# A change to a kernel

A Trainium2 kernel in raw Bass. Each change is traced through the code before it is run; then its result is given, and at the end why.

## The inputs

The reference program's inputs, by name, type and shape:

~~~text
x: float32 [32, 256, 256]
ctx_1024: float32 [32, 77, 256]
g_xattn: float32 [2]
g_ffn: float32 [2]
L0_xattn_Wq: float32 [256, 256]
L0_xattn_bq: float32 [256]
L0_xattn_Wkv: float32 [512, 256]
L0_xattn_bkv: float32 [512]
L0_xattn_Wo: float32 [256, 256]
L0_xattn_bo: float32 [256]
L0_ffn_w_freq_real: float32 [256, 256]
L0_ffn_w_freq_imag: float32 [256, 256]
L0_ffn_bias: float32 [256]
L1_xattn_wq: float32 [256, 256]
L1_xattn_wk: float32 [256, 256]
L1_xattn_wv: float32 [256, 256]
L1_xattn_wo: float32 [256, 256]
L1_xattn_rel_bias: float32 [32, 16]
L1_ffn_gate_w: float32 [8, 256]
L1_ffn_w_up: float32 [8, 512, 256]
L1_ffn_w_down: float32 [8, 256, 512]
L1_ffn_expert_bias: float32 [8]
~~~

## The kernel

This version passes the check below. Parts that the changes do not touch are left out, as marked.

~~~python
import math
from contextlib import ExitStack, contextmanager
import numpy as np
import concourse.bass as bass
from concourse import mybir
F32, F32R, BF16 = mybir.dt.float32, mybir.dt.float32r, mybir.dt.bfloat16
U32, I32 = mybir.dt.uint32, mybir.dt.int32
ALU, ACT, AX = mybir.AluOpType, mybir.ActivationFunctionType, mybir.AxisListType
P = 128
B, T, D = 32, 256, 256
S = 77
H, DH = 16, 16
G, HG = 2, 8
NC, NK = T // P, D // P
S0, S1 = 64, S - 64
NJ = HG // 2
MAIN, REST = HG * S0, HG * S1
KEYS = MAIN + REST
VW = DH + 1
GV = HG * VW
E, HID = 8, 512
NH = HID // P
TOK = B * T
PAIRS = B // 2
CAP = TOK + P
IDLE = E * CAP
NT = 2 * TOK // P + E
DEEP = 4
ROW = D + 1
EPS = 1e-5
LINE = T + S - 1
TURNS = ("t0", "a0", "t1", "t2", "a1", "t3")
def buckets(distance):
    nb, most = 16, 128
    rp = np.abs(distance)
    exact = nb // 2
    ratio = np.log(np.maximum(rp, 1).astype(np.float32) / np.float32(exact))
    large = exact + (ratio / np.float32(math.log(most / exact)) * np.float32(nb - exact)).astype(np.int32)
    return (distance > 0) * nb + np.where(rp < exact, rp, np.minimum(large, nb - 1))
def constants():
    p = np.arange(P)
# ... lines 42 to 45 left out
    for g in range(G):
        for h in range(HG):
            expand[g * HG + h, g, h * S0:(h + 1) * S0] = 1
            expand[g * HG + h, g, MAIN + h * S1:MAIN + (h + 1) * S1] = 1
    before = p[:, None] < p[None, :]
    k = np.arange(LINE)
    hot = np.zeros((32, LINE))
    hot[buckets(S - 1 - k), k] = 1
    a = 2 * np.pi * (np.outer(np.arange(D), np.arange(D)) % D) / D
    f = np.float32
    return {
        "c_ident": ident.astype(f), "c_head_of_dim": head_of_dim.astype(f), "c_head_of_rest": head_of_rest.astype(f),
        "c_expand": expand.reshape(H, -1).astype(f), "c_before": before.astype(f), "c_hot": hot.astype(f),
        "c_cos": np.cos(a).astype(f), "c_sin": np.sin(a).astype(f),
    }
WQ0, WK0, WO0, WQ1, WK1, WO1, WF, WV0, WV1 = range(9)
WQ, WK, WO = (WQ0, WQ1), (WK0, WK1), (WO0, WO1)
def build(nc, a, out):
    acc = out
    sorted_rows = nc.dram_tensor("sorted_rows", [IDLE + P, ROW], F32, kind="Internal").ap()
    bias_line = nc.dram_tensor("bias_line", [H, LINE], F32, kind="Internal").ap()
# ... lines 67 to 69 left out
    def sbuf(ctx, name, shape, dt=F32):
        return ctx.enter_context(nc.sbuf_tensor(name, shape, dt))
    with keep:
        sems = {}
        def sem(name):
            if name not in sems:
                sems[name] = keep.enter_context(nc.semaphore(name))
            return sems[name]
        bank = [keep.enter_context(nc.psum_tensor(f"bank{i}", [P, 512], F32)) for i in range(5, 8)]
        sc = keep.enter_context(nc.psum_tensor("scores", [P, 5, 512], F32))
# ... lines 80 to 126 left out
        SP = S + 1
# ... lines 128 to 176 left out
        WEIGHTS = ((WQ0, "wq0_t"), (WK0, "wk0_t"), (WO0, "wo0_t"), (WV0, "wv0_t"),
# ... lines 178 to 180 left out
        fft_vt, wf_full = (rflat[1][:, n * 512:(n + 1) * 512].rearrange("p (k d) -> p k d", k=NK) for n in range(2))
        before_f = x_end[:, 0, 0:P]
        bias_f = pr[0][:].rearrange("p g j t -> p (g j) t")
        bias_rest_f = pr_rest[0][:]
        bias_t_f = pr[1][:].rearrange("p g j t -> p (g j t)").rearrange("p (c g h s) -> p c g h s", c=NC, g=G, h=HG)
        vflat = vb[:].rearrange("p l u n -> p (l u n)")
        expand_raw = vflat[0:H, 0:G * KEYS].rearrange("p (g n) -> p g n", g=G)
        hot_raw = vflat[0:32, 1280:1280 + LINE]
        line_sb = vflat[0:H, 2600:2600 + LINE]
        bias_t_rest_f = vflat[:, 2048:2048 + NC * G * REST].rearrange("p (c g h s) -> p c g h s", c=NC, g=G, h=HG)
        bank_ht = (sc[:, 4], bankC[:])
        SMALL = 16 * 16
        TABLES = 16 * (2 + HG + 4 * NC)
        LINKS = 56
        TOKEN_BANKS = (2, 0, 3, 1)
        def view(t, offset, dims, part0=0, parts=P):
            row = t[:].ap[0][0]
            return bass.AP(t, part0 * row + offset, [[row, parts], *dims])
        sb2 = lambda name, shape, dt=F32: sbuf(part2, name, shape, dt)
        part1.close()
        up_hi = sb2("up_hi", [P, E, NK * HID], F32R)
        up_lo = sb2("up_lo", [P, E, NK * HID], F32R)
        down_hi = sb2("down_hi", [P, E, NH * D], F32R)
        down_lo = sb2("down_lo", [P, E, NH * D], F32R)
        raw = [sb2(f"raw{i}", [P, 1024]) for i in range(4)]
        xe = [sb2(f"xe{i}", [P, ROW]) for i in range(DEEP)]
        ids = [sb2(f"ids{i}", [P, 1], U32) for i in range(DEEP)]
        xt_hi = [sb2(f"xt_hi{i}", [P, NK, P], F32R) for i in range(2)]
        xt_lo = [sb2(f"xt_lo{i}", [P, NK, P], F32R) for i in range(2)]
        relu = [sb2(f"relu{i}", [P, HID]) for i in range(2)]
        h = [sb2(f"h{i}", [P, HID]) for i in range(2)]
        ht_hi = [sb2(f"ht_hi{i}", [P, NH, P], F32R) for i in range(2)]
        ht_lo = [sb2(f"ht_lo{i}", [P, NH, P], F32R) for i in range(2)]
        y = [sb2(f"y{i}", [P, D]) for i in range(DEEP)]
        def passes(hi_a, lo_a, hi_b, lo_b):
            return ((hi_a, hi_b), (lo_a, hi_b), (hi_a, lo_b))
        def cols(t, l, u, g, tile):
            return t[:, l, u, g, tile * P:tile * P + (P if tile < NJ else REST)]
        def carrier(engine):
            engine.sem_inc(sem("carried"), 1)
        def num(t, per, more):
            return t[0] * per + (t[1] * per + more)
        def wait(engine, name, value):
            if not isinstance(value, int) or value > 0:
                engine.wait_ge(sem(name), value)
        def half(do, a, slots):
            def fill(slot):
                for stage, *args in slots.get(slot, ()):
                    do[stage](*args)
            do["queries"](*a)
            fill(1)
            do["by_token"](*a, 0)
            fill(2)
            for n in range(1, 5):
                do["by_token"](*a, n)
            do["join_max"](*a)
            do["queries_low"](*a, 0)
            fill(3)
            do["queries_low"](*a, 1)
            do["turn_max"](*a)
            fill(4)
            do["by_key"](*a, 0)
            do["exp"](*a, 0)
            fill(5)
            do["by_key"](*a, 1)
            fill(6)
            do["exp"](*a, 1)
            do["by_key"](*a, 2)
            do["exp"](*a, 2)
            fill(7)
            do["sums"](*a, 0, 0)
            do["sums"](*a, 0, 1)
            fill(8)
            do["sums"](*a, 1, 0)
            fill(9)
            do["sums"](*a, 1, 1)
            fill(10)
        def steps(*parts):
            return {n: [step for part in parts for step in part.get(n, ())] for n in range(1, 11)}
        def ffn_steps(u, t, more):
            return {1: [("turn", "a0", u, t, False)], 2: [("turn_low", "a0", u, t)], 3: [("output", 0, u, t)], 4: [("norm", 1, u, t)],
                    6: [("turn", "t1", u, t, more)], 7: [("turn_low", "t1", u, t), ("ffn", u, t)], 8: [("norm", 2, u, t)],
                    9: [("turn", "t2", u, t, False), ("turn_low", "t2", u, t)]}
        def router_steps(u, t, more):
            return {1: [("turn", "a1", u, t, False)], 2: [("turn_low", "a1", u, t)], 3: [("output", 1, u, t)], 4: [("norm", 3, u, t)],
                    5: [("turn", "t3", u, t, more)], 6: [("turn_low", "t3", u, t), ("gate", u, t)], 7: [("choose", u, t)],
                    9: [("weights", u, t)], 10: [("places", u, t), ("weigh", u, t), ("send", u, t)]}
        def start_steps(u, t):
            return {5: [("stats0", u, t)], 6: [("norm", 0, u, t)], 7: [("turn", "t0", u, t, False)], 8: [("turn_low", "t0", u, t)]}
        def spread_steps(l, u, t):
            return {4: [("spread", l, u, t, 0)], 5: [("spread", l, u, t, 1), ("spread", l, u, t, 2)], 6: [("spread", l, u, t, 3)]}
        def part1_order(do, fori):
            every = ("queries", "by_token", "join_max", "queries_low", "turn_max", "by_key", "exp", "sums", "turn", "turn_low", "output",
                     "norm", "ffn", "gate", "choose", "weights", "places", "stats0", "spread", "weigh", "send", "split_ctx", "keys", "values",
                     "values_rest", "loads", "load_x", "store_x")
            do = {name: do.get(name, lambda *args: None) for name in every}
            def first_half(t, *more):
                half(do, (0, t, 0), steps(*more, {4: [("values", 1, t)], 6: [("values_rest", 1, t)]}, spread_steps(0, 1, t), start_steps(1, t)))
            def second_half(t, more):
                n = (t[0], t[1] + 1)
                half(do, (1, t, 0), steps(ffn_steps(0, t, False), spread_steps(1, 0, t),
                                          {7: [("split_ctx", 0, n), ("split_ctx", 1, n)]} if more else {}))
            def third_half(t, more):
                n = (t[0], t[1] + 1)
                half(do, (0, t, 1), steps(ffn_steps(1, t, more), spread_steps(1, 1, t), {3: [("keys", 0, n)]} if more else {}))
            def fourth_half(t, more):
                n = (t[0], t[1] + 1)
                extra = (spread_steps(0, 0, n), {3: [("keys", 1, n)], 4: [("values", 0, n)], 6: [("values_rest", 0, n)]},
                         start_steps(0, n)) if more else ()
                half(do, (1, t, 1), steps(router_steps(0, t, more), *extra))
            start = (0, 0)
            do["loads"](start)
            for u in range(2):
                do["load_x"](u, start)
            for u in range(2):
                do["split_ctx"](u, start)
            for l in range(2):
                do["keys"](l, start)
            for n in range(4):
                do["spread"](0, 0, start, n)
            do["values"](0, start)
            do["values_rest"](0, start)
            do["stats0"](0, start)
            do["norm"](0, 0, start)
            do["turn"]("t0", 0, start, False)
            do["turn_low"]("t0", 0, start)
            first_half(start)
            with fori(0, PAIRS - 1) as it:
                t, n = (it, 0), (it, 1)
                do["loads"](n)
                second_half(t, True)
                third_half(t, True)
                do["load_x"](0, n)
                do["store_x"](0, t)
                fourth_half(t, True)
                do["load_x"](1, n)
                do["store_x"](1, t)
                first_half(n, router_steps(1, t, False))
            t = (PAIRS - 1, 0)
            second_half(t, False)
            third_half(t, False)
            do["store_x"](0, t)
            fourth_half(t, False)
            do["store_x"](1, t)
            for slot in router_steps(1, t, False).values():
                for stage, *args in slot:
                    do[stage](*args)
        def in_order(fori, up, x_turn, down, h_turn):
            x_turn(0, 0)
            up(0, 0)
            x_turn(0, 1)
            h_turn(0, 0)
            up(0, 1)
            for j in range(1, DEEP):
                x_turn(0, j + 1)
                down(0, j - 1)
                h_turn(0, j)
                up(0, j + 1)
            with fori(0, NT // DEEP - 2) as k:
                for j in range(DEEP, 2 * DEEP):
                    x_turn(k, j + 1)
                    down(k, j - 1)
                    h_turn(k, j)
                    up(k, j + 1)
            k = NT // DEEP - 2
            for j in range(DEEP, 2 * DEEP):
                if j + 1 < 2 * DEEP:
                    x_turn(k, j + 1)
                down(k, j - 1)
                h_turn(k, j)
                if j + 1 < 2 * DEEP:
                    up(k, j + 1)
            down(k, 2 * DEEP - 1)
        block = keep.enter_context(nc.Block())
        @block.sync
        def _(sp):
            small = [
                (ident[:], a["c_ident"]), (head_of_dim[:], a["c_head_of_dim"]), (head_of_rest[:], a["c_head_of_rest"]),
                (before_f[:], a["c_before"]), (table[:], a["L1_xattn_rel_bias"]),
                (bq[:], a["L0_xattn_bq"].rearrange("(g p) -> p g", p=P)),
                (bk[:, 0, :], a["L0_xattn_bkv"][0:D].rearrange("(g p) -> p g", p=P)),
                (bv_row[:], a["L0_xattn_bkv"][D:2 * D].partition_broadcast(P)),
                (bo_row[:], a["L0_xattn_bo"].partition_broadcast(P)),
                (ffn_row[:], a["L0_ffn_bias"].partition_broadcast(P)),
                (eb_row[:], a["L1_ffn_expert_bias"].partition_broadcast(P)),
                (gates[:, 0:2], a["g_xattn"].partition_broadcast(P)),
                (gates[:, 2:4], a["g_ffn"].partition_broadcast(P)),
                (wg_raw[:], a["w_gate_t"].rearrange("(k p) n -> p k n", p=P)),
                (expand_raw, a["c_expand"].rearrange("p (g n) -> p g n", g=G)), (hot_raw, a["c_hot"]),
            ]
# ... lines 371 to 400 left out
            def loads(t):
                for u in range(2):
                    wait(sp, f"c_hi_ready{u}", num(t, 1, 0))
                    wait(sp, f"c_lo_ready{u}", num(t, 1, 0))
                    sp.dma_start(ctx[u][:], a["ctx_t"][bass.ds(num(t, 2, u), 1), :, :]
                                 .rearrange("b (k p) s -> p (b k) s", p=P)).then_inc(sem(f"ctx_in{u}"), 16)
            def load_x(u, t):
                wait(sp, f"x_added{u}", num(t, 3, 0))
                sp.dma_start(x[u][:], a["x_rows"][bass.ds(num(t, 2 * T, u * T), T), :]
                             .rearrange("(c p) d -> p c d", p=P)).then_inc(sem(f"x_in{u}"), 16)
            def store_x(u, t):
                sp.wait_ge(sem(f"x_added{u}"), num(t, 3, 3))
                sp.dma_start(acc[bass.ds(num(t, 2 * T, u * T), T), :].rearrange("(c p) d -> p c d", p=P), x_end[:])\
                  .then_inc(sem(f"x_out{u}"), 16)
# ... lines 415 to 430 left out
            def load(k, j):
                if j >= DEEP:
                    sp.wait_ge(sem("xe_used"), k * DEEP + (j - DEEP + 1))
                    sp.wait_ge(sem("ids_ready"), k * DEEP + (j - DEEP + 1))
                carrier(sp)
                row = sp.value_load(tile_table[0:1, bass.ds(k * DEEP + j, 1)], min_val=0, max_val=IDLE)
                sp.dma_start(xe[j % DEEP][:], sorted_rows[bass.ds(row, P), :]).then_inc(sem(f"xe_in{j % DEEP}"), 16)
# ... lines 438 to 443 left out
        def _(pool):
# ... lines 445 to 447 left out
            pool.iota(iota_e[:], pattern=[[1, E]], base=0, channel_multiplier=0,
                      allow_small_or_imprecise_dtypes=True).then_inc(sem("consts"), 1)
            pool.iota(first_row[:], pattern=[[CAP, E]], base=0, channel_multiplier=0,
                      allow_small_or_imprecise_dtypes=True).then_inc(sem("consts"), 1)
            pool.iota(run[:], pattern=[[CAP, E]], base=0, channel_multiplier=0,
                      allow_small_or_imprecise_dtypes=True).then_inc(sem("consts"), 1)
            pool.iota(token_id[:], pattern=[[P, NC]], base=0, channel_multiplier=1,
                      allow_small_or_imprecise_dtypes=True).then_inc(sem("consts"), 1)
            pool.iota(tile_table[:, 0:NT], pattern=[[1, NT]], base=0, channel_multiplier=0).then_inc(sem("consts"), 1)
            pool.iota(own_row[:], pattern=[[0, 1]], base=0, channel_multiplier=1,
                      allow_small_or_imprecise_dtypes=True).then_inc(sem("consts"), 1)
            pool.memset(zero_rows[:, 0:D], 0.0).then_inc(sem("zero_ready"), 1)
            pool.iota(zero_rows[:, D:ROW], pattern=[[0, 1]], base=TOK, channel_multiplier=1,
                      allow_small_or_imprecise_dtypes=True).then_inc(sem("zero_ready"), 1)
            pool.wait_ge(sem("bias_t_ready"), 2)
            pool.wait_ge(sem("small_copied"), 5)
# ... lines 464 to 477 left out
            def split_ctx(u, t):
                pool.wait_ge(sem(f"c_hi_ready{u}"), num(t, 1, 1))
                pool.tensor_tensor(c_lo[:, :, u, 0:2 * S0].rearrange("p k (e s) -> p k e s", e=2),
                                  ctx[u][:, :, None, 0:S0].to_broadcast([P, NK, 2, S0]),
                                  c_hi[:, :, u, 0:2 * S0].rearrange("p k (e s) -> p k e s", e=2), ALU.subtract)
                pool.tensor_tensor(c_lo[:, :, u, 2 * S0:].rearrange("p k (h s) -> p k h s", h=HG),
                                  ctx[u][:, :, None, S0:S].to_broadcast([P, NK, HG, S1]),
                                  c_hi[:, :, u, 2 * S0:].rearrange("p k (h s) -> p k h s", h=HG), ALU.subtract)\
                   .then_inc(sem(f"c_lo_ready{u}"), 1)
            def pow_var(s, u, t):
                pool.wait_ge(sem(f"var_ready{u}"), num(t, 4, s + 1))
                pool.tensor_tensor(rstd[u][:], var[u][:], half_power[:], ALU.pow).then_inc(sem(f"rstd_ready{u}"), 1)
            def norm(s, u, t):
                if s < 2:
                    pool.wait_ge(sem(f"xn_ready{u}"), num(t, 4, s + 1))
                    pool.tensor_tensor(x[u][:], x[u][:], (bo_row, ffn_row)[s][:, None, :].to_broadcast([P, NC, D]), ALU.add)\
                        .then_inc(sem(f"x_biased{u}"), 1)
            def spread(l, u, t, n):
# ... lines 496 to 504 left out
                pool.tensor_tensor(to[:, l, u, g, MAIN:KEYS].rearrange("p (h s) -> p h s", h=HG),
                                   k[:, l, g, u, None, S0:S].to_broadcast([P, HG, S1]), mask.to_broadcast([P, HG, S1]), ALU.mult)\
                    .then_inc(sem(f"kb_ready{l}{u}"), 1)
            def send(u, t):
                pool.wait_ge(sem(f"place_ready{u}"), num(t, 1, 1))
                pool.wait_ge(sem(f"routed_ready{u}"), num(t, 1, 1))
                pool.wait_ge(sem(f"id_ready{u}"), num(t, 1, 1))
                carrier(pool)
                for j in range(2):
                    for c in range(NC):
                        pool.indirect_dma_start(
                            out=sorted_rows, out_offset=bass.IndirectOffsetOnAxis(ap=place[u][:, j, c:c + 1], axis=0),
                            in_=routed[u][:, j, c, :], in_offset=None).then_inc(sem(f"scattered{u}"), 16)
            pool.wait_ge(sem("consts"), 9)
            pool.wait_ge(sem("setup_vec"), 1)
            part1_order({
                "split_ctx": split_ctx, "stats0": lambda u, t: pow_var(0, u, t), "output": lambda l, u, t: pow_var(2 * l + 1, u, t),
                "ffn": lambda u, t: pow_var(2, u, t), "norm": norm, "spread": spread, "send": send,
            }, pool.Fori)
            pool.wait_ge(sem("ends_ready"), 1)
# ... lines 525 to 541 left out
        def _(act):
# ... lines 543 to 551 left out
            for w, _name in WEIGHTS:
                scale = gates[:, WO.index(w):WO.index(w) + 1] if w in WO else 1.0
                act.activation(w_hi[:, w], w_raw[w], ACT.Copy, scale=scale).then_inc(sem("w_hi_ready"), 1)
            act.wait_ge(sem("wf_sum"), 1)
# ... lines 556 to 563 left out
            def split_ctx(u, t):
                act.wait_ge(sem(f"ctx_in{u}"), num(t, 16, 16))
                if u == 0:
                    wait(act, "v_done1", num(t, 2, 0))
                act.activation(c_hi[:, :, u, 0:2 * S0].rearrange("p k (e s) -> p k e s", e=2),
                               ctx[u][:, :, None, 0:S0].to_broadcast([P, NK, 2, S0]), ACT.Copy)
                act.activation(c_hi[:, :, u, 2 * S0:].rearrange("p k (h s) -> p k h s", h=HG),
                               ctx[u][:, :, None, S0:S].to_broadcast([P, NK, HG, S1]), ACT.Copy).then_inc(sem(f"c_hi_ready{u}"), 1)
            def keys(l, t):
                act.wait_ge(sem(f"k_done{l}"), num(t, 1, 1))
                for u in range(2):
                    wait(act, f"kb_ready{l}{u}", num(t, 4, 0))
                for g in range(G):
                    last = act.activation(k_hi[:, l, g].rearrange("p u s -> p (u s)"), bankC[:, g * 2 * SP:(g + 1) * 2 * SP],
                                          ACT.Identity, bias=bk[:, l, g:g + 1])
                last.then_inc(sem(f"k_hi_ready{l}"), 1)
            def turn(name, u, t, more):
                act.wait_ge(sem(f"turned{u}"), num(t, len(TURNS), TURNS.index(name) + 1))
                act.activation(t_hi[u][:].rearrange("p k t -> p (k t)"), bankC[:], ACT.Copy).then_inc(sem(f"t_hi_ready{u}"), 1)
            def queries(u, t, l):
                act.wait_ge(sem(f"q_done{u}"), num(t, 2, l + 1))
                for g in range(G):
                    act.activation(q_hi[u][:, g], bankA[:, g * T:(g + 1) * T], ACT.Identity,
                                   bias=bq[:, g:g + 1] if l == 0 else bk[:, 1, g:g + 1]).then_inc(sem(f"q_hi_ready{u}"), 1)
            def turn_max(u, t, l):
                act.wait_ge(sem(f"mt_done{u}"), num(t, 2, l + 1))
                act.activation(neg_mx[u][:], sc[0:H, 0, 0:T], ACT.Copy, scale=-1.0).then_inc(sem(f"neg_mx_ready{u}"), 1)
            def exp(u, t, l, g):
                scale = DH ** -0.5 if l == 0 else 1.0
                if g == 0:
                    wait(act, f"pvc_done{u}", num(t, 2 * NC, l * NC))
                act.wait_ge(sem(f"sc_done{u}"), num(t, 2 * (G + 1), l * (G + 1) + g + 1))
                if g < G:
                    act.activation(pr[u][:, g].rearrange("p j t -> p (j t)"), sc[:, 2 * g:2 * g + 2, :].rearrange("p b n -> p (b n)"),
                                   ACT.Exp, scale=scale).then_inc(sem(f"exp_done{u}"), 1)
                else:
                    act.activation(pr_rest[u][:].rearrange("p g t -> p (g t)"), sc[0:REST, 4, :], ACT.Exp, scale=scale)\
                        .then_inc(sem(f"exp_done{u}"), 1)
            def choose(u, t):
                act.wait_ge(sem(f"z_done{u}"), num(t, 1, 1))
                act.activation(es[u][:].rearrange("p c e -> p (c e)"), bankB[:, 0:NC * E], ACT.Exp, scale=-1.0)\
                    .then_inc(sem(f"es_ready{u}"), 1)
            def weigh(u, t):
                act.wait_ge(sem(f"weight_ready{u}"), num(t, 1, 1))
                wait(act, f"scattered{u}", num(t, 64, 0))
                for j in range(2):
                    for c in range(NC):
                        last = act.activation(routed[u][:, j, c, 0:D], xr[:, c, :], ACT.Copy, scale=weight[u][:, j, c:c + 1])
                last.then_inc(sem(f"routed_ready{u}"), 1)
            part1_order({"split_ctx": split_ctx, "keys": keys, "turn": turn, "queries": queries, "turn_max": turn_max,
                         "exp": exp, "choose": choose, "weigh": weigh}, act.Fori)
            for n in range(2 * E):
                act.wait_ge(sem(f"raw_in{n % 4}"), 16 * (n // 4 + 1))
                act.activation((up_hi, down_hi)[n % 2][:, n // 2], raw[n % 4][:], ACT.Copy).then_inc(sem("part_hi"), 1)
            def xt_part(k, j):
                act.wait_ge(sem("xe_used"), k * DEEP + (j + 1))
                act.activation(xt_hi[j % 2][:].rearrange("p k t -> p (k t)"), sc[:, j % 2, 0:D], ACT.Copy).then_inc(sem("xt_hi_ready"), 1)
            def up_part(k, j):
                act.wait_ge(sem("up_done"), k * DEEP + (j + 1))
                act.activation(relu[j % 2][:], sc[:, 2 + j % 2, :], ACT.Relu).then_inc(sem("relu_ready"), 1)
            def down_part(k, j):
                act.wait_ge(sem("down_done"), k * DEEP + (j + 1))
                if j >= DEEP:
                    act.wait_ge(sem("added"), k * (DEEP * 16) + (j + 1 - DEEP) * 16)
                act.activation(y[j % DEEP][:], (bankA, bankB)[j % 2][:, 0:D], ACT.Copy, scale=gates[:, 3:4]).then_inc(sem("y_ready"), 1)
            def ht_part(k, j):
                act.wait_ge(sem("ht_done"), k * DEEP + (j + 1))
                act.activation(ht_hi[j % 2][:].rearrange("p k t -> p (k t)"), bank_ht[j % 2], ACT.Copy).then_inc(sem("ht_hi_ready"), 1)
            in_order(act.Fori, up_part, xt_part, down_part, ht_part)
        @block.vector
        def _(dve):
            links = [0]
            def link(ins, t=(0, 0)):
                links[0] += 1
                ins.then_inc(sem("dve_link"), 1)
                dve.wait_ge(sem("dve_link"), links[0] if isinstance(t[0], int) else t[0] * LINKS + links[0])
            dve.wait_ge(sem("fft_in"), 64)
            dve.tensor_scalar(fft_neg, fft_in[:, 3], -1.0, None, ALU.mult).then_inc(sem("fft_uv_out"), 1)
# ... lines 642 to 651 left out
            for n, (w, _name) in enumerate(WEIGHTS):
                dve.wait_ge(sem("w_hi_ready"), n + 1)
                scale = gates[:, WO.index(w):WO.index(w) + 1] if w in WO else 1.0
                last = dve.scalar_tensor_tensor(out=w_lo[:, w], in0=w_raw[w], scalar=scale, in1=w_hi[:, w],
                                                op0=ALU.mult, op1=ALU.subtract)
# ... lines 657 to 672 left out
            dve.wait_ge(sem("v_ones"), 16)
            def keys(l, t):
                dve.wait_ge(sem(f"k_hi_ready{l}"), num(t, 1, 1))
                for g in range(G):
                    last = dve.scalar_tensor_tensor(
                        out=k_lo[:, l, g].rearrange("p u s -> p (u s)"), in0=bankC[:, g * 2 * SP:(g + 1) * 2 * SP],
                        scalar=bk[:, l, g:g + 1], in1=k_hi[:, l, g].rearrange("p u s -> p (u s)"), op0=ALU.add, op1=ALU.subtract)
                last.then_inc(sem(f"k_lo_ready{l}"), 1)
            def stats_of(s, u, t):
                rows = x_end if s == 3 else x[u]
                if s == 0:
                    dve.wait_ge(sem(f"x_in{u}"), num(t, 16, 16))
                for c in range(NC):
                    last = dve.bn_stats(stats[u][:, c], rows[:, c])
                link(last, t)
                carrier(dve)
                for c in range(NC):
                    last = dve.bn_aggr(mv[u][:, c], stats[u][:, c])
                link(last, t)
                dve.tensor_scalar(var[u][:], mv[u][:, :, 1], EPS, None, ALU.add).then_inc(sem(f"var_ready{u}"), 1)
            def norm(s, u, t):
                dve.wait_ge(sem(f"rstd_ready{u}"), num(t, 4, s + 1))
                if s == 3:
                    wait(dve, f"routed_ready{1 - u}", num(t, 1, u))
                rows, to = (x_end, xr) if s == 3 else (x[u], xn[u])
                for c in range(NC):
                    last = dve.tensor_scalar(to[:, c], rows[:, c], mv[u][:, c, 0:1], rstd[u][:, c:c + 1], ALU.subtract, ALU.mult)
                last.then_inc(sem(f"xn_ready{u}"), 1)
            def turn_low(name, u, t):
                dve.wait_ge(sem(f"t_hi_ready{u}"), num(t, len(TURNS), TURNS.index(name) + 1))
                dve.tensor_tensor(t_lo[u][:].rearrange("p k t -> p (k t)"), bankC[:],
                                  t_hi[u][:].rearrange("p k t -> p (k t)"), ALU.subtract).then_inc(sem(f"t_lo_ready{u}"), 1)
            def add_x(s, u, t):
                dve.wait_ge(sem(f"o_done{u}"), num(t, 3, s + 1))
                if s < 2:
                    dve.wait_ge(sem(f"x_biased{u}"), num(t, 2, s + 1))
                else:
                    wait(dve, f"x_out{1 - u}", num(t, 16, 16 * u))
                dve.tensor_tensor((x_end if s == 2 else x[u])[:].rearrange("p c d -> p (c d)"), x[u][:].rearrange("p c d -> p (c d)"),
                                  bankB[:], ALU.add).then_inc(sem(f"x_added{u}"), 1)
                dve.wait_ge(sem(f"x_added{u}"), num(t, 3, s + 1))
                stats_of(s + 1, u, t)
            def values(u, t):
                dve.wait_ge(sem(f"v_done{u}"), num(t, 2, 1))
                for l in range(2):
                    for e in range(2):
                        dst = view(vb, (l * 2 + u) * G * NJ * GV + e * VW, [[NJ * GV, G], [GV + 2 * VW, NJ], [1, DH]], e * S0, S0)
                        pat = [[P, G], [2 * DH, NJ], [1, DH]]
                        src = view(bankA, l * D + e * DH, pat, e * S0, S0)
                        if l == 0:
                            last = dve.tensor_tensor(dst, src, view(bv_row, e * DH, pat, e * S0, S0), ALU.add)
                        else:
                            last = dve.tensor_copy(dst, src)
                last.then_inc(sem(f"v_ready{u}"), 1)
            def values_rest(u, t):
                dve.wait_ge(sem(f"v_done{u}"), num(t, 2, 2))
                wait(dve, f"v_ready{1 - u}", num(t, 2, 2 * u))
                link(dve.tensor_tensor(v_tmp[:], bankA[0:REST, 0:D], bv_row[0:REST, :], ALU.add), t)
                for g in range(G):
                    mask = head_of_rest[0:REST, :, None].to_broadcast([REST, HG, DH])
                    dve.tensor_tensor(vr[:, 0, u, g, :, 0:DH], v_tmp[:, g * P:(g + 1) * P].rearrange("p (h d) -> p h d", h=HG), mask, ALU.mult)
                    last = dve.tensor_tensor(vr[:, 1, u, g, :, 0:DH], bankA[0:REST, D + g * P:D + (g + 1) * P].rearrange("p (h d) -> p h d", h=HG), mask, ALU.mult)
                last.then_inc(sem(f"v_ready{u}"), 1)
            def queries_low(u, t, l, g):
                dve.wait_ge(sem(f"q_hi_ready{u}"), num(t, 2 * G, l * G + G))
                dve.scalar_tensor_tensor(
                    out=q_lo[u][:, g], in0=bankA[:, g * T:(g + 1) * T], scalar=bq[:, g:g + 1] if l == 0 else bk[:, 1, g:g + 1],
                    in1=q_hi[u][:, g], op0=ALU.add, op1=ALU.subtract).then_inc(sem(f"q_lo_ready{u}"), 1)
            def by_token(u, t, l, n):
                dve.wait_ge(sem(f"m_done{u}"), num(t, 10, l * 5 + n + 1))
                if n < NC * G:
                    b = TOKEN_BANKS[n]
                    c, g = b // G, b % G
                    dve.tensor_reduce(mx[u][:, c, g * HG:(g + 1) * HG], sc[:, b, :].rearrange("p (h s) -> p h s", h=HG),
                                      AX.X, ALU.max).then_inc(sem(f"m_read{u}"), 1)
                else:
                    dve.tensor_reduce(mx_rest[:].rearrange("p c h -> p (c h)"), sc[:, 4, 0:NC * G * REST].rearrange("p (h s) -> p h s", s=S1),
                                      AX.X, ALU.max).then_inc(sem(f"m_read{u}"), 1)
            def join_max(u, t, l):
                dve.wait_ge(sem(f"m_read{u}"), num(t, 10, l * 5 + 5))
                dve.tensor_tensor(mx[u][:], mx[u][:], mx_rest[:], ALU.max).then_inc(sem(f"mx_ready{u}"), 1)
            def sums(u, t, l, c, g):
                if g == 0:
                    return
                o = sc[:, c, 0:H * VW].rearrange("p (h v) -> p h v", v=VW)
                dve.wait_ge(sem(f"pvc_done{u}"), num(t, 2 * NC, l * NC + c + 1))
                link(dve.reciprocal(rden[:, c], o[:, :, DH]), t)
                dve.tensor_tensor(xn[u][:, c].rearrange("p (h d) -> p h d", d=DH), o[:, :, 0:DH],
                                  rden[:, c, :, None].to_broadcast([P, H, DH]), ALU.mult).then_inc(sem(f"attn_ready{u}"), 1)
            def choose(u, t):
                dve.wait_ge(sem(f"es_ready{u}"), num(t, 1, 1))
                link(dve.tensor_scalar(e1[:], es[u][:], 1.0, None, ALU.add), t)
# ... lines 765 to 773 left out
                link(last, t)
            def weights(u, t):
                link(dve.tensor_copy(top_f[:], top_i[:, :, 0:2]), t)
                for j in range(2):
# ... lines 778 to 791 left out
                link(dve.tensor_scalar(token_id[:], token_id[:], float(T), None, ALU.add), t)
            def places(u, t):
                dve.wait_ge(sem(f"ranks_done{u}"), num(t, 1, 1))
                ranks = bankB
# ... lines 796 to 806 left out
            def loop(start, end):
                before = links[0]
                with dve.Fori(start, end) as it:
                    yield it
                    assert links[0] - before == LINKS, links[0] - before
                links[0] = before + (end - start) * LINKS
            part1_order({
                "keys": keys, "stats0": lambda u, t: stats_of(0, u, t), "norm": norm, "turn_low": turn_low,
                "output": lambda l, u, t: add_x(2 * l, u, t), "ffn": lambda u, t: add_x(1, u, t), "values": values,
                "values_rest": values_rest, "queries_low": queries_low, "by_token": by_token, "join_max": join_max, "sums": sums,
                "choose": choose, "weights": weights, "places": places,
            }, loop)
            after = link
            after(dve.tensor_copy(tile_no[:], tile_table[:, 0:NT]))
            after(dve.tensor_scalar(ends_f[:, 0:E], run[:], own_row[:, 0:1], None, ALU.add))
            after(dve.tensor_scalar(ends_f[:, E:E + 1], own_row[:], float(IDLE), None, ALU.add))
            dve.tensor_copy(ends[:], ends_f[:]).then_inc(sem("ends_ready"), 1)
            after(dve.tensor_tensor(count[:], run[:], first_row[:], ALU.subtract))
            after(dve.tensor_scalar(count_i[:], count[:], float(P - 1), None, ALU.add))
            after(dve.tensor_scalar(tiles_i[:], count_i[:], P.bit_length() - 1, None, ALU.arith_shift_right))
            after(dve.tensor_copy(tiles_f[:], tiles_i[:]))
            after(dve.tensor_copy(until[:, 0:1], tiles_f[:, 0:1]))
# ... lines 829 to 852 left out
            def xt_part(k, j):
                dve.wait_ge(sem("xe_used"), k * DEEP + (j + 1))
                if j >= DEEP:
                    dve.wait_ge(sem("added"), k * (DEEP * 16) + (j + 1 - DEEP) * 16)
                dve.tensor_copy(ids[j % DEEP][:], xe[j % DEEP][:, D:ROW]).then_inc(sem("ids_ready"), 1)
                dve.wait_ge(sem("xt_hi_ready"), k * DEEP + (j + 1))
                dve.tensor_tensor(xt_lo[j % 2][:].rearrange("p k t -> p (k t)"), sc[:, j % 2, 0:D],
                                  xt_hi[j % 2][:].rearrange("p k t -> p (k t)"), ALU.subtract).then_inc(sem("xt_lo_ready"), 1)
            def up_part(k, j):
                dve.wait_ge(sem("relu_ready"), k * DEEP + (j + 1))
                dve.scalar_tensor_tensor(out=h[j % 2][:], in0=sc[:, 2 + j % 2, :], scalar=0.0, in1=relu[j % 2][:], op0=ALU.max, op1=ALU.mult)\
                   .then_inc(sem("h_ready"), 1)
            def ht_part(k, j):
                dve.wait_ge(sem("ht_hi_ready"), k * DEEP + (j + 1))
                dve.tensor_tensor(ht_lo[j % 2][:].rearrange("p k t -> p (k t)"), bank_ht[j % 2],
                                  ht_hi[j % 2][:].rearrange("p k t -> p (k t)"), ALU.subtract).then_inc(sem("ht_lo_ready"), 1)
            in_order(dve.Fori, up_part, xt_part, lambda k, j: None, ht_part)
        @block.tensor
        def _(pe):
            def product(dst, pairs):
                for n, (w, m) in enumerate(pairs):
                    last = pe.matmul(dst, w, m, start=n == 0, stop=n == len(pairs) - 1)
                return last
# ... lines 876 to 889 left out
            last.then_inc(sem("fft_done"), 1)
            def keys(l, t):
                for u in range(2):
                    pe.wait_ge(sem(f"c_hi_ready{u}"), num(t, 1, 1))
                    pe.wait_ge(sem(f"c_lo_ready{u}"), num(t, 1, 1))
                if l == 1:
                    pe.wait_ge(sem("k_lo_ready0"), num(t, 1, 1))
                for g in range(G):
                    part = slice(g * P, (g + 1) * P)
                    last = product(bankC[:, g * 2 * SP:(g + 1) * 2 * SP],
                                   [(w[:, WK[l], k, part], m[:, k, :, S0:S0 + SP]) for k in range(NK)
                                    for w, m in passes(w_hi, w_lo, c_hi, c_lo)])
                last.then_inc(sem(f"k_done{l}"), 1)
            def values(u, t):
                if u == 0:
                    wait(pe, "q_lo_ready1", num(t, 2 * G, 0))
                else:
                    pe.wait_ge(sem("q_lo_ready0"), num(t, 2 * G, G))
                product(bankA[:], [(m[:, k, u, 0:P], w[:, WV0:WV0 + 2, k]) for k in range(NK)
                                   for m, w in passes(c_hi, c_lo, w_hi, w_lo)]).then_inc(sem(f"v_done{u}"), 1)
            def values_rest(u, t):
                pe.wait_ge(sem(f"v_ready{u}"), num(t, 2, 1))
                product(bankA[0:REST], [(m[:, k, u, P:P + REST], w[:, WV0:WV0 + 2, k]) for k in range(NK)
                                        for m, w in passes(c_hi, c_lo, w_hi, w_lo)]).then_inc(sem(f"v_done{u}"), 1)
            def turn(name, u, t, more):
                if name == "t0":
                    pe.wait_ge(sem("k_lo_ready1"), num(t, 1, 1))
# ... lines 917 to 927 left out
            def turned(name, u, t):
                pe.wait_ge(sem(f"t_hi_ready{u}"), num(t, len(TURNS), TURNS.index(name) + 1))
                pe.wait_ge(sem(f"t_lo_ready{u}"), num(t, len(TURNS), TURNS.index(name) + 1))
            def rows_by(name, u, w, t):
                turned(name, u, t)
                for c in range(NC):
                    part = slice(c * P, (c + 1) * P)
                    last = product(bankB[:, c * D:(c + 1) * D],
                                   [(m[:, k, part], n[:, w, k]) for k in range(NK) for m, n in passes(t_hi[u], t_lo[u], w_hi, w_lo)])
                last.then_inc(sem(f"o_done{u}"), 1)
            def output(l, u, t):
                if (u, l) == (0, 0):
                    wait(pe, "place_ready1", num(t, 1, 0))
                if (u, l) == (1, 1):
                    pe.wait_ge(sem("place_ready0"), num(t, 1, 1))
                rows_by(f"a{l}", u, WO[l], t)
            def ffn(u, t):
                rows_by("t1", u, WF, t)
            def queries(u, t, l):
                turned(f"t{2 * l}", u, t)
                if l == 0:
                    pe.wait_ge(sem(f"v_ready{u}"), num(t, 2, 2))
                for g in range(G):
                    part = slice(g * P, (g + 1) * P)
                    last = product(bankA[:, g * T:(g + 1) * T],
                                   [(w[:, WQ[l], k, part], m[:, k]) for k in range(NK) for w, m in passes(w_hi, w_lo, t_hi[u], t_lo[u])])
                last.then_inc(sem(f"q_done{u}"), 1)
# ... lines 955 to 969 left out
            def turn_max(u, t, l):
                pe.wait_ge(sem(f"mx_ready{u}"), num(t, 2, l + 1))
                for c in range(NC):
                    last = pe.transpose(sc[0:H, 0, c * P:(c + 1) * P], mx[u][:, c], ident[:])
                last.then_inc(sem(f"mt_done{u}"), 1)
# ... lines 975 to 988 left out
            def sums(u, t, l, c, g):
                if (c, g) == (0, 0):
                    pe.wait_ge(sem(f"exp_done{u}"), num(t, 2 * (G + 1), (l + 1) * (G + 1)))
                    pe.wait_ge(sem(f"v_ready{u}"), num(t, 2, 2))
                part = slice(c * P, (c + 1) * P)
                first = ((l * 2 + u) * G + g) * NJ * GV
                pairs = [(pr[u][:, g, j, part], vflat[:, first + j * GV:first + (j + 1) * GV]) for j in range(NJ)]
                pairs.append((pr_rest[u][:, g, part], vr[:, l, u, g].rearrange("p h v -> p (h v)")))
                last = product(sc[:, c, g * GV:(g + 1) * GV], pairs)
                if g == G - 1:
                    last.then_inc(sem(f"pvc_done{u}"), 1)
            def gate(u, t):
                turned("t3", u, t)
                for c in range(NC):
                    part = slice(c * P, (c + 1) * P)
                    last = product(bankB[:, c * E:(c + 1) * E],
                                   [(m[:, k, part], n[:, k]) for k in range(NK) for m, n in passes(t_hi[u], t_lo[u], wg_hi, wg_lo)])
                last.then_inc(sem(f"z_done{u}"), 1)
            def places(u, t):
                pe.wait_ge(sem(f"hot_ready{u}"), num(t, 1, 1))
                flat = hot_sum[:].rearrange("p c e -> p (c e)")
                pe.matmul(bankB[:, 0:NC * E], before_b[:], flat, start=True, stop=True)
                pe.matmul(bankB[:, NC * E:2 * NC * E], ones_b[:], flat, start=True, stop=True).then_inc(sem(f"ranks_done{u}"), 1)
            pe.wait_ge(sem("setup_vec"), 1)
            pe.wait_ge(sem("setup_act"), 1)
# ... lines 1014 to 1021 left out
            def expert_of(k, j):
                return pe.value_load(tile_table[0:1, bass.ds(k * DEEP + (j + NT), 1)], min_val=0, max_val=E - 1)
            def x_turn(k, j):
                pe.wait_ge(sem(f"xe_in{j % DEEP}"), k * 16 + (j // DEEP + 1) * 16)
                for n in range(NK):
                    last = pe.transpose(sc[:, j % 2, n * P:(n + 1) * P], xe[j % DEEP][:, n * P:(n + 1) * P], ident[:])
                last.then_inc(sem("xe_used"), 1)
            next_expert = {}
            def up(k, j):
                e = next_expert.pop(j) if j in next_expert else expert_of(k, j)
                pe.wait_ge(sem("xt_hi_ready"), k * DEEP + (j + 1))
                pe.wait_ge(sem("xt_lo_ready"), k * DEEP + (j + 1))
                product(sc[:, 2 + j % 2], [(m[:, n], w.rearrange("p e n -> p (e n)")[:, bass.ds(e * (NK * HID) + n * HID, HID)]) for n in range(NK)
                                           for m, w in passes(xt_hi[j % 2], xt_lo[j % 2], up_hi[:], up_lo[:])]).then_inc(sem("up_done"), 1)
            def h_turn(k, j):
                if j != 2 * DEEP - 1 or not isinstance(k, int):
                    next_expert[j + 1] = expert_of(k, j + 1)
                pe.wait_ge(sem("h_ready"), k * DEEP + (j + 1))
                for n in range(NH):
                    last = pe.transpose(bank_ht[j % 2][:, n * P:(n + 1) * P], h[j % 2][:, n * P:(n + 1) * P], ident[:])
                last.then_inc(sem("ht_done"), 1)
            def down(k, j):
                e = expert_of(k, j)
                pe.wait_ge(sem("ht_hi_ready"), k * DEEP + (j + 1))
                pe.wait_ge(sem("ht_lo_ready"), k * DEEP + (j + 1))
                if j >= 2:
                    pe.wait_ge(sem("y_ready"), k * DEEP + (j - 1))
                product((bankA, bankB)[j % 2][:, 0:D], [(m[:, n], w.rearrange("p e n -> p (e n)")[:, bass.ds(e * (NH * D) + n * D, D)]) for n in range(NH)
                                                        for m, w in passes(ht_hi[j % 2], ht_lo[j % 2], down_hi[:], down_lo[:])]).then_inc(sem("down_done"), 1)
            in_order(pe.Fori, up, x_turn, down, h_turn)
        part2.close()
_CONSTANTS = constants()
def kernel(**inputs):
# ... lines 1055 to 1070 left out
    aps = {k: nc.dram_tensor(k, v.shape, mybir.dt.from_np(v.dtype), kind="ExternalInput").ap() for k, v in arrays.items()}
    out = nc.dram_tensor("out", [TOK + P, D], F32, kind="ExternalOutput").ap()
# ... lines 1073 to 1076 left out
~~~

## The check

Each version is built for the chip and then run in the instruction-level simulator with its race detector on. The run must end, and the outputs must be finite and agree with the reference within bounds. A version can fail by a data race, a semaphore race, a deadlock, NaN or inf, wrong values, a read of memory that it has not written, or a refusal by the build. The simulator fills memory that was never written with NaN and refuses most reads of bytes that still belong to an earlier tile.

## Change 1, to the kernel above

~~~diff
--- before.py
+++ after.py
@@ -223,7 +223,7 @@
         def wait(engine, name, value):
             if not isinstance(value, int) or value > 0:
                 engine.wait_ge(sem(name), value)
-        def half(do, a, slots):
+        def half(do, a, early, slots):
             def fill(slot):
                 for stage, *args in slots.get(slot, ()):
                     do[stage](*args)
@@ -235,8 +235,11 @@
                 do["by_token"](*a, n)
             do["join_max"](*a)
             do["queries_low"](*a, 0)
+            if early:
+                do["queries_low"](*a, 1)
             fill(3)
-            do["queries_low"](*a, 1)
+            if not early:
+                do["queries_low"](*a, 1)
             do["turn_max"](*a)
             fill(4)
             do["by_key"](*a, 0)
@@ -263,10 +266,10 @@
                     9: [("turn", "t2", u, t, False), ("turn_low", "t2", u, t)]}
         def router_steps(u, t, more):
             return {1: [("turn", "a1", u, t, False)], 2: [("turn_low", "a1", u, t)], 3: [("output", 1, u, t)], 4: [("norm", 3, u, t)],
-                    5: [("turn", "t3", u, t, more)], 6: [("turn_low", "t3", u, t), ("gate", u, t)], 7: [("choose", u, t)],
+                    6: [("turn", "t3", u, t, more)], 7: [("turn_low", "t3", u, t), ("gate", u, t)], 8: [("choose", u, t)],
                     9: [("weights", u, t)], 10: [("places", u, t), ("weigh", u, t), ("send", u, t)]}
         def start_steps(u, t):
-            return {5: [("stats0", u, t)], 6: [("norm", 0, u, t)], 7: [("turn", "t0", u, t, False)], 8: [("turn_low", "t0", u, t)]}
+            return {5: [("stats0", u, t)], 7: [("norm", 0, u, t)], 8: [("turn", "t0", u, t, False)], 9: [("turn_low", "t0", u, t)]}
         def spread_steps(l, u, t):
             return {4: [("spread", l, u, t, 0)], 5: [("spread", l, u, t, 1), ("spread", l, u, t, 2)], 6: [("spread", l, u, t, 3)]}
         def part1_order(do, fori):
@@ -275,19 +278,19 @@
                      "values_rest", "loads", "load_x", "store_x")
             do = {name: do.get(name, lambda *args: None) for name in every}
             def first_half(t, *more):
-                half(do, (0, t, 0), steps(*more, {4: [("values", 1, t)], 6: [("values_rest", 1, t)]}, spread_steps(0, 1, t), start_steps(1, t)))
+                half(do, (0, t, 0), True, steps({4: [("values", 1, t)], 6: [("values_rest", 1, t)]}, spread_steps(0, 1, t), start_steps(1, t), *more))
             def second_half(t, more):
                 n = (t[0], t[1] + 1)
-                half(do, (1, t, 0), steps(ffn_steps(0, t, False), spread_steps(1, 0, t),
+                half(do, (1, t, 0), False, steps(ffn_steps(0, t, False), spread_steps(1, 0, t),
                                           {7: [("split_ctx", 0, n), ("split_ctx", 1, n)]} if more else {}))
             def third_half(t, more):
                 n = (t[0], t[1] + 1)
-                half(do, (0, t, 1), steps(ffn_steps(1, t, more), spread_steps(1, 1, t), {3: [("keys", 0, n)]} if more else {}))
+                half(do, (0, t, 1), False, steps(ffn_steps(1, t, more), spread_steps(1, 1, t), {3: [("keys", 0, n)]} if more else {}))
             def fourth_half(t, more):
                 n = (t[0], t[1] + 1)
                 extra = (spread_steps(0, 0, n), {3: [("keys", 1, n)], 4: [("values", 0, n)], 6: [("values_rest", 0, n)]},
                          start_steps(0, n)) if more else ()
-                half(do, (1, t, 1), steps(router_steps(0, t, more), *extra))
+                half(do, (1, t, 1), True, steps(*extra, router_steps(0, t, more)))
             start = (0, 0)
             do["loads"](start)
             for u in range(2):
~~~

### Trace

1. The hunks in order.
 - Hunk 1: `half` takes a flag `early`.
 - Hunk 2: with `early`, `queries_low(*a, 1)` runs before `fill(3)`. It touches bankA, `q_lo[u]` and `q_lo_ready`.
 - Hunk 3: `router_steps` moves `turn t3` from slot 5 to 6, `turn_low`/`gate` from 6 to 7, and `choose` from 7 to 8 (bankC, `t_hi/t_lo`, bankB, `es`). `start_steps` moves `norm 0` to slot 7, `turn t0` to 8 and `turn_low` to 9 (`xn`, bankC).
 - Hunk 4: `first_half` and `fourth_half` pass True and now put the router parts last in each slot. `second_half` and `third_half` pass False and keep their part order.
 - No shape, buffer, semaphore or dtype is new.

2. `queries_low` early. On the vector queue it waits `q_hi_ready{u}` for `l * G + G`, which comes from `queries` at the top of the same half. It reads bankA before `values` overwrites it in slot 4. For `values(1, t)` PE waits `q_lo_ready0 >= 4t+2`; for `values(0, n)` it waits `q_lo_ready1 >= 4(t+1)`. Both increments stand earlier in the half than slot 4, now as before. The move only advances them.

3. Does the count of links change? The stages per loop trip are the same multiset, so `assert links[0] - before == LINKS` still sees 56. The link value in each wait is counted in trace order, so that stays consistent too.

4. Router and start for one `u`: `t_hi[u]`, `t_lo[u]` and `turned{u}`. In `first_half` with u=1 the order is now t3 (slot 6), its low part and `gate` (slot 7), t0 (slot 8), its low part (slot 9). `TURNS` counts need t3 of pair t before t0 of the next, which holds. PE's `gate` executes `turned("t3", ...)`, waiting on both `t_hi_ready` and `t_lo_ready`, before t0 is issued to bankC. That covers ACT's and the vector engine's reads of bankC. Overwriting `t_hi[1]` while `gate` reads it: PE's t0 transposes follow `gate` in order, ACT waits for them through `turned1`, and matmuls complete in program order by the Trainium skill's TensorE page. That pair closes.

5. Statistics: `norm(3, u)` reads `mv[u]` and `rstd[u]` in slot 4, and `stats0` writes `mv[u]` in slot 5. The order is as before. `norm 0` in slot 7 waits `rstd_ready{u} >= 4t+1`, and the pool's `pow_var` in slot 5 supplies it. `xn[u]` was last read by the a1 transposes of slot 1, and `turn_low a1` on the vector queue has waited past them through `t_hi_ready`.

6. bankB: `gate` now in slot 7, `choose` in slot 8, `places` in slot 10. `gate` is behind t3, which depends on `norm(3)`, which follows `add_x` on the vector queue, so the output rows have been read. `places` needs `hot_ready`, which comes out of the selection after `choose`. `weights` in slot 9 still follows `choose` in slot 8.

7. Can the order deadlock? All engines take stages from the same list. The stages that supply a wait (`norm` before `turn`, `turn` before `turn_low`, `gate` before `choose`) stay in front of it in that list. `load_x(0, n)` waits for `x_added0` from slot 3 of `fourth_half` on the sync queue only, and its consumer `stats0` is in slot 5. No cycle appears. In the tail, the router dictionary runs 1,2,3,4,6,7,8,9,10, also in dependency order.

8. Part order inside slots. Slot 4 of `first_half`: `values(1)`, `spread`, then `norm(3, 1)`; these use bankA and `xr` and share nothing. Slot 8: `turn t0`, then `choose`; bankC and bankB. Slot 3 of `fourth_half` is the interesting one. Before: `output(1, 0, t)`, then `keys(1, n)`. Now: `keys(1, n)`, then `output(1, 0, t)`.

9. What did `output` give `keys`? PE's `output` goes through `rows_by("a1", 0, ...)` into `turned`, which waits `t_hi_ready0` and `t_lo_ready0` for a1 (count 6t+5). Those increments come from ACT `turn` and vector `turn_low`, both reading `bankC[:]`. PE's `keys` writes `bankC[:, g * 2 * SP:(g + 1) * 2 * SP]`, that is columns 0 to 4·78 = 312, inside what the a1 turn left in bankC. So `output`'s two waits also stood in front of that overwrite.

10. Does `keys` itself wait for the bankC readers? Its waits are `c_hi_ready{u}`, `c_lo_ready{u}` and, for l=1, `k_lo_ready0 >= t+1`. Trip it=0, n=(0,1): `c_hi_ready` and `c_lo_ready` reach 2 from `split_ctx` in slot 7 of `second_half`; `k_lo_ready0` reaches 2 from `keys(0, n)` in slot 3 of `third_half`. All precede `fourth_half`. None follows the a1 turn of slot 1.

11. Does another PE wait between slot 1 and slot 3 of `fourth_half` cover it? PE's list there is `queries(1)`, `turn a1` for u=0, `by_token` 0 to 4, `keys(1)`; `turn_max`, which waits `mx_ready1`, comes only after `fill(3)`. PE's `by_token` is left out, so its waits cannot be quoted. Its work needs `q_hi[1]`, produced by ACT before ACT's a1 copy, and score banks freed by earlier halves. Each of `by_token`'s first five outputs has its own bank (2, 0, 3, 1, 4), so nothing in the printed lines calls for a wait on `m_read1` beyond the vector engine's `turn_low a1`. Nothing printed orders it.

12. Timing of that pair: the vector engine does `by_token` 0, then `turn_low a1` reading all of bankC after ACT's copy. PE meanwhile may run on into `keys(1)` and write bankC with `start=True`. The PSUM page of the Trainium skill says a TensorE write with another engine's read in one bank and quadrant collides and is not arbitrated. If the write comes first, `t_lo` is also taken from key values, so the numbers would be wrong as well.

13. `keys(0, n)` in `third_half`: its part order is unchanged, `output(0, 1, t)` first, so its guard remains. The t3 turn after `keys(1)` carries `more`; its lines are left out, and the added distance does not weaken any wait.

14. Weighing: slots, counts, bankA and bankB close. The one open access is PE `keys(1, n)` on bankC against ACT's and the vector engine's reads of the a1 turn, on every loop trip beginning with the first. Only an unseen `by_token` wait could save it. The forecast is an unordered PSUM access reported by the race detector, ahead of any wrong value.

Verdict before the run: it fails with a data race (chance of passing: 10 in 100).

### Result

The version failed with a data race.

~~~text
PsumBankConflict: PSUM bank conflict (core 0): PE WRITE(bank7) and the earlier Activation READ(bank7) both use PSUM bank 2, partitions 0-31, and nothing orders them: the earlier instruction is Activation instruction #63 and engine PE is only synchronized with Activation instructions through #62.
Prior Instruction I-901 : ACT Activation wait:S[turned0]>=R[Activation_tmp_887] out=[dt.float32r@t_hi0_set:[[512, 128], [1, 512]]] in=[dt.float32@bank7_set:[[512, 128], [1, 512]], 0, 1, 0] func=ActivationFunctionType.Copy  update:S[t_hi_ready0]++1
Current Instruction I-3046 :  PE Matmult wait:S[k_lo_ready0]>=R[PE_tmp_2868] out=[dt.float32@bank7_set:[[512, 128], [1, 156]]] in=[dt.float32r@c_hi_set+64:[[928, 128], [232, 2], [1, 78]], dt.float32r@w_hi_set+2048:[[4608, 128], [1, 128]]] start_tensor_calc=True stop_tensor_calc=False tile_size=(128, 128) tile_position=(0, 0) 
~~~

## Trying a fix

Steps 9 to 12 found this fault. `bank7` is `bankC`: ACT's a1 copy into `t_hi0` is instruction #63, while PE's `keys(1, n)`, waiting only on `k_lo_ready0`, knows ACT through #62. The repair must restore both a1 waits ahead of that write while keeping the new slot order.

~~~diff
--- before.py
+++ after.py
@@ -897,4 +897,6 @@
                     pe.wait_ge(sem(f"c_lo_ready{u}"), num(t, 1, 1))
                 if l == 1:
+                    wait(pe, "t_hi_ready0", num(t, len(TURNS), -1))
+                    wait(pe, "t_lo_ready0", num(t, len(TURNS), -1))
                     pe.wait_ge(sem("k_lo_ready0"), num(t, 1, 1))
                 for g in range(G):
~~~

For n=(it, 1) both waits ask for 6·it+5, the count after a1 of the old pair, so ACT and the vector engine have read bankC. At the start the value is -1 and `wait` emits nothing. Both suppliers stand in slots 1 and 2, before `keys`, so no cycle appears. The link count is unchanged. The remaining risk is a later fault hidden by this one, in the left-out lines of `turn` or `by_token`; it looks small. Chance of passing: 88 in 100.

The patched version passed the check.

The run confirms that the patch cures the fault; the patched version was not run on a chip. The part order stays; PE only gives up running `keys(1, n)` ahead of the a1 readers. "waiting only on `k_lo_ready0`" is false: `keys` also waits on `c_hi_ready` and `c_lo_ready`. "must restore both" is too strong: vector `turn_low` waits on `t_hi_ready0`, so the `t_lo_ready0` wait alone should do (not run). `fourth_half`'s part order is another place to mend.

## Why change 1 failed

The rule, from the message and the Trainium skill's PSUM page: two engines may not use one bank and quadrant unordered. Before the change, the waits of `output` in `turned` stood ahead of `keys` on PE and protected these lines. The page says hardware does not arbitrate, and an early write would also replace data still to be read; harm is possible on a chip, depending on timing (not run).

The trace in hindsight. The forecast was right, by the real cause. Steps 8 to 10 decided it, and their numbers hold on recount: 6t+5 for a1, 4·78 = 312 columns, `k_lo_ready0` at 2. Step 11 rested on the left-out `by_token`; the message settles that doubt for the ACT read. Step 12's vector reader is not named by the message. No second fault showed: the patched version passed.

To carry over. When stages of one engine are reordered, list the waits that the earlier stage performed for the later one, even where the two write different PSUM banks, as `output` and `keys` do. Then check that the later stage's write is still ordered after the last accesses to its bank by other engines, through a wait of its own, an earlier wait on its queue, or a chain through another engine.
